# A change to a kernel

A Trainium2 kernel in raw Bass. Each change is traced through the code before it is run; then its result is given, and at the end why.

## The inputs

From the reference program:

~~~python
kernel_name = 'mk_adaln_d2_jaxref_r8_7abfa1'
~~~

The reference program's inputs, by name, type and shape:

~~~text
L0_attn_x: float32 [1, 1024, 256]
L0_attn_Wq: float32 [256, 256]
L0_attn_bq: float32 [256]
L0_attn_Wk: float32 [256, 256]
L0_attn_bk: float32 [256]
L0_attn_Wv: float32 [256, 256]
L0_attn_bv: float32 [256]
L0_attn_Wg: float32 [256, 256]
L0_attn_bg: float32 [256]
L0_attn_Wo: float32 [256, 256]
L0_attn_bo: float32 [256]
L0_ffn_gate_W_packed: int32 [2048, 128]
L0_ffn_gate_scales: float32 [2048, 8]
L0_ffn_up_W_packed: int32 [2048, 128]
L0_ffn_up_scales: float32 [2048, 8]
L0_ffn_down_W_packed: int32 [256, 1024]
L0_ffn_down_scales: float32 [256, 64]
L0_c: float32 [1, 256]
L0_wmod: float32 [256, 1536]
L1_attn_Wq: float32 [256, 256]
L1_attn_bq: float32 [256]
L1_attn_Wk: float32 [256, 256]
L1_attn_bk: float32 [256]
L1_attn_Wv: float32 [256, 256]
L1_attn_bv: float32 [256]
L1_attn_Wo: float32 [256, 256]
L1_attn_bo: float32 [256]
L1_ffn_ln1_w: float32 [256]
L1_ffn_ln2_w: float32 [256]
L1_ffn_Wq: float32 [256, 256]
L1_ffn_Wk: float32 [256, 256]
L1_ffn_Wv: float32 [256, 256]
L1_ffn_Wo: float32 [256, 256]
L1_ffn_A: float32 [256, 16]
L1_ffn_B: float32 [16, 1024]
L1_ffn_W_in_base: float32 [1024, 256]
L1_ffn_W_up_base: float32 [1024, 256]
L1_ffn_W_down: float32 [256, 1024]
L1_c: float32 [1, 256]
L1_wmod: float32 [256, 1536]
~~~

## The kernel

This version passes the check below. Parts that the changes do not touch are left out, as marked.

~~~python
from contextlib import ExitStack
import numpy as np
import concourse.bass as bass
from concourse import mybir
ALU = mybir.AluOpType
ACT = mybir.ActivationFunctionType
AX = mybir.AxisListType.X
F32 = mybir.dt.float32
F32R = mybir.dt.float32r
BF16 = mybir.dt.bfloat16
I32 = mybir.dt.int32
U16 = mybir.dt.uint16
P = 128
T = 1024
D = 256
H = 16
DH = D // H
NT = T // P
KC = D // P
HALF = 512
NH = T // HALF
CHUNK = 64
F0, F1 = 2048, 1024
FC = (F0 // P, F1 // P)
FC_BASE = (0, F0 // P)
R = 16
# ... lines 27 to 36 stand in the diff
def p2_cols(c, kt):
# ... lines 38 to 51 stand in the diff
        order.append((what, i, b, holder[b]))
# ... lines 53 to 75 stand in the diff
        for b in pending:
# ... lines 77 to 87 stand in the diff
ORDER = attention_order()
def build(nc, a, out):
    ctx = ExitStack()
    with ctx:
        def sb(name, shape, dt=F32):
            return ctx.enter_context(nc.sbuf_tensor(name, shape, dt))
        def sem(name):
            return ctx.enter_context(nc.semaphore(name))
        def overlay(*groups):
            made, most, size = [], 0, {F32: 4, F32R: 4, I32: 4, BF16: 2, U16: 2}
            for group in groups:
                with ExitStack() as e:
                    made.append([e.enter_context(nc.sbuf_tensor(*x)) for x in group])
                most = max(most, sum(int(np.prod(x[1][1:])) * size[x[2]] for x in group))
# ... lines 102 to 109 left out
        h_hi = sb("h_hi", [P, KC, T], F32R)
        h_lo = sb("h_lo", [P, KC, T], F32R)
# ... lines 112 to 117 left out
        (wmod0, raw0), (wmod1,), (parts, vp), (b_hi, m_hi) = overlay(
            [("wmod0", [P, KC, 1536], F32), ("raw0", [P, 5, KC, D], F32)],
            [("wmod1", [P, KC, 1536], F32)],
            [("parts", [P, 2, 3, T], BF16), ("vp", [P, NT, H, 32], F32)],
# ... lines 122 to 124 left out
        (packed, wf_hi, wf_lo, wd, nib, sgn, dbl, r16, gl, it, it_hi, it_lo), _l0, (nat,), (qr, kr) = overlay(
            [(pk, [P, 3 * F0], I32), ("wf_hi", [P, 2, 6 * P], F32R), ("wf_lo", [P, 2, 6 * P], F32R),
             ("wd", [P, 2, 6 * P], F32), ("nib", [P, 2, 3 * P], U16), ("sgn", [P, 2, 3 * P], U16),
             ("dbl", [P, 2, 3 * P], BF16), ("r16", [P, 3 * P], U16), ("gl", [P, 2, HALF], F32),
             ("it", [P, 2, HALF], F32), ("it_hi", [P, 2, HALF], F32R), ("it_lo", [P, 2, HALF], F32R)],
# ... lines 130 to 132 left out
            [("qr", [P, H, T], BF16), ("kr", [P, H, T], BF16)])
        _, v1, g, qT, cum, km = _l0
        (qk,), (pt,), (parts3,) = overlay([("qk", [P, NT, 2 * D], F32)], [("pt", [P, 4, 2, HALF], F32)],
                                          [("parts3", [P, 2, 3, T], BF16)])
        part_sets = [[parts[:, 0], parts[:, 1], other[:, 0], other[:, 1]] for other in (parts2, parts3)]
        t1 = sb("t1", [P, 2, HALF])
        t2 = sb("t2", [P, 2, HALF])
        osb = t1
# ... lines 141 to 159 left out
        rs = sb("rs", [P, NT])
        ss = sb("ss", [P, NT])
        ident = sb("ident", [P, P])
        identb = sb("identb", [P, P], BF16)
        ones = sb("ones", [P, P])
        bd = sb("bd", [P, VW])
# ... lines 166 to 175 stand in the diff
        a_rep = sb("a_rep", [P, KC, 96])
        a_hi = sb("a_hi", [P, KC, 96], F32R)
        a_lo = sb("a_lo", [P, KC, 96], F32R)
        woa = sb("woa", [P, KC, 96])
        b_raw = sb("b_raw", [P, F1])
        psum = ctx.enter_context(nc.psum_tensor("psum", [P, 8, HALF], F32))
        bank = [psum[:, i, :] for i in range(8)]
        scr = nc.dram_tensor("parts_scratch", [4, P, 3, T], BF16, kind="Internal").ap()
        names = """ld_x ld_vec ld_wmod0 ld_wmod0b ld_raw0 ld_bias ld_rope ld_packed ld_scales ld_wmod1
# ... lines 185 to 189 left out
            pj vj qk_b v_b g_b rp_t1 rp_t2 rp_add el_ex el_f sg
            q_t q_e kv kmd cu oc cd cr ca att_w
            att_t at_e wo_m ysem bt x_upd
            qt sp_h sp_r sp_m sp_l pw qr_ld0 qr_ld1 qr_ld2 qr_ld3 vp_e
            p1_s p1_mx m_max m_step m_t m_c m_ld0 m_ld1 s2 ex pv ob ot at_r
            u_t ss_ok ss_ve ss_sd ss_rs dg rb_m rb_ok a_f a_hi_s woa_m woa_ok ab
            z_m z_ok ha_m mm_f mm_h mm_ok bst h_f h_hi_s h_ok fs
            dq w_sc wf_t wf_h wf_l g_m u_m gl_s it_s it_h it_l fdn out_done""".split()
        names += [f"nat{i}" for i in range(FC[1])]
        S = {n: sem(n) for n in names}
        block = ctx.enter_context(nc.Block())
        @block.sync
        def _(sp):
            def load(dst, src, s):
                sp.dma_start(dst, src).then_inc(S[s], 16)
# ... lines 205 to 238 left out
            sp.wait_ge(S["b_zero"], 1)
            for i in range(3):
                load(b_raw[32 * i:32 * i + R, :], a["L1_ffn_B"], "ld_b")
            sp.wait_ge(S["mod_mm"], 2)
            load(wmod1[:, :, :], a["L1_wmod"].rearrange("(c p) n -> p c n", p=P), "ld_wmod1")
            sp.wait_ge(S["wt_t"], 9)
            for i, n in enumerate("qkvo"):
                load(raw[:, i], a[f"L1_ffn_W{n}"].rearrange("(o p) k -> p o k", p=P), "ld_raw2")
            def spread(l, dt):
                for is_k in range(2):
                    w2 = 2 * dt + is_k
                    sp.wait_ge(S["sp_l"], 2 * (4 * l + w2 + 1))
                    sp.dma_start(scr[w2], part_sets[l][w2][:, :, :]).then_inc(S["pw"], 16)
                for four in range(2):
                    for is_k, (dst, order) in enumerate([(qr, (0, 1, 0, 1, 0, 2)), (kr, (1, 1, 2, 2, 0, 1))]):
                        w2 = 2 * dt + is_k
                        if four == 0:
                            sp.wait_ge(S["pw"], 16 * (4 * l + 2 * dt + 2))
                        for slot, part in enumerate(order):
# ... lines 258 to 275 stand in the diff
                         a[f"L1_ffn_{n}"][f * P:(f + 1) * P, :], f"nat{f}")
                load(nat[:, 2 * F0 + f * D:2 * F0 + (f + 1) * D].rearrange("p (o k) -> p o k", o=KC),
                     a["L1_ffn_W_down"][:, f * P:(f + 1) * P].rearrange("(o p) k -> p o k", p=P), f"nat{f}")
            xout = out.rearrange("o (t p) d -> p (o t) d", p=P)
            for v in range(4):
                sp.wait_ge(S["x_upd"], 12 + v + 1)
                sp.dma_start(xout[:, 2 * v:2 * v + 2, :], x[:, 2 * v:2 * v + 2, :]).then_inc(S["out_done"], 16)
            sp.wait_ge(S["out_done"], 64)
        @block.tensor
        def _(pe):
            def mm3(dst, st_hi, st_lo, mv_hi, mv_lo, first, last):
                pe.matmul(dst, st_hi, mv_hi, start=first, stop=False)
                pe.matmul(dst, st_hi, mv_lo, start=False, stop=False)
                return pe.matmul(dst, st_lo, mv_hi, start=False, stop=last)
            def weight(i, src, split_before=0):
# ... lines 291 to 293 left out
                for kc in range(KC):
                    for o in range(KC):
                        m = pe.transpose(b[:, kc * D + o * P:kc * D + (o + 1) * P],
                                         src[:, o, kc * P:(kc + 1) * P], ident[:, :])
                m.then_inc(S["wt_t"], 1)
            def layer_norm(n):
                for u in range(4):
                    half, dt = divmod(u, 2)
# ... lines 302 to 308 left out
            def token_major(t, dst, c0, c1):
                for kc in range(KC):
                    m = mm3(dst, h_hi[:, kc, t * P:(t + 1) * P], h_lo[:, kc, t * P:(t + 1) * P],
                            w_hi[:, kc, c0:c1], w_lo[:, kc, c0:c1], kc == 0, kc == KC - 1)
                return m
            def attention_transposes(k):
                for u in range(4):
                    half, dt = divmod(u, 2)
# ... lines 317 to 321 left out
            def out_projection(k):
                for u in range(4):
                    half, dt = divmod(u, 2)
                    pe.wait_ge(S["at_e"], 4 * k + 2 * half + 2)
                    for kc in range(KC):
                        m = pe.matmul(bank[2 + u][:, :], woT[k][:, kc, dt * P:(dt + 1) * P],
                                      attT[k][:, kc, half * HALF:(half + 1) * HALF],
                                      start=kc == 0, stop=kc == KC - 1)
# ... lines 330 to 340 left out
            def mlp_weights(f, i):
                n = FC_BASE[f] + i
                if f == 0:
                    pe.wait_ge(S["w_sc"], i + 1)
                    src = [wd[:, i % 2, m * D:(m + 1) * D].rearrange("p (c k) -> p c k", c=2) for m in range(3)]
                else:
                    pe.wait_ge(S[f"nat{i}"], 48)
                    src = [nat[:, m * F0 + i * D:m * F0 + (i + 1) * D].rearrange("p (c k) -> p c k", c=2)
                           for m in range(3)]
                if n:
                    pe.wait_ge(S["wf_l"], 2 * n)
                for m in range(2):
                    for c in range(2):
                        q = pe.transpose(bank[6][:, (2 * m + c) * P:(2 * m + c + 1) * P], src[m][:, c, :], ident[:, :])
                q.then_inc(S["wf_t"], 1)
                for c in range(2):
                    q = pe.transpose(bank[7][:, c * P:(c + 1) * P], src[2][:, c, :], ident[:, :])
                q.then_inc(S["wf_t"], 1)
            def mlp_in(f, n):
                i, half = divmod(n, 2)
# ... lines 361 to 363 left out
                    pe.wait_ge(S["wf_l"], 2 * (FC_BASE[f] + i + 1))
                if N:
                    pe.wait_ge(S["gl_s"], N)
                tok = slice(half * HALF, (half + 1) * HALF)
                for kc in range(KC):
                    w = slice(kc * P, (kc + 1) * P)
# ... lines 370 to 375 stand in the diff
                if N:
                    pe.wait_ge(S["it_s"], N)
                for kc in range(KC):
                    w = slice(2 * P + kc * P, 2 * P + (kc + 1) * P)
                    m = mm3(bank[5][:, :], wf_hi[:, b, w], wf_lo[:, b, w], h_hi[:, kc, tok], h_lo[:, kc, tok],
                            kc == 0, kc == KC - 1)
                m.then_inc(S["u_m"], 1)
            def mlp_down(f, n):
                i, half = divmod(n, 2)
# ... lines 385 to 387 left out
                for dt in range(KC):
                    w = slice(4 * P + dt * P, 4 * P + (dt + 1) * P)
                    m = mm3(bank[2 * half + dt][:, :], wf_hi[:, b, w], wf_lo[:, b, w],
                            it_hi[:, N % 2, :], it_lo[:, N % 2, :], i == 0, i == FC[f] - 1)
                m.then_inc(S["fdn"], 1)
            def mlp(f):
                units = 2 * FC[f]
                for n in range(units + 1):
# ... lines 396 to 399 left out
                    if n % 2 == 0 and n // 2 + 1 < FC[f]:
                        mlp_weights(f, n // 2 + 1)
# ... lines 402 to 404 left out
            def modulation(wmod, l, b, j):
                for kc in range(KC):
                    m = pe.matmul(bank[b][:, j:j + 1], wmod[:, kc, j * P:(j + 1) * P], silc[:, l, kc:kc + 1],
                                  start=kc == 0, stop=kc == KC - 1)
# ... lines 409 to 423 left out
            for t in range(NT):
# ... lines 425 to 431 left out
                token_major(t, bank[5 + 2 * (t % 2)][:, :], 512, 1024).then_inc(S["vj"], 1)
# ... lines 433 to 443 left out
            def kv_chunk(c):
                t, r = divmod(c, 2)
                rows = slice(CHUNK * r, CHUNK * (r + 1))
# ... lines 447 to 455 left out
            def out_chunk(c):
                t, r = divmod(c, 2)
                rows = slice(CHUNK * r, CHUNK * (r + 1))
# ... lines 459 to 489 left out
            for i in range(2):
                pe.wait_ge(S["at_e"], i + 1)
# ... lines 492 to 497 left out
            mlp_weights(0, 0)
# ... lines 499 to 513 left out
            for t in range(NT):
# ... lines 515 to 519 left out
                token_major(t, bank[5 + 2 * (t % 2)][:, 0:D], 512, 768).then_inc(S["vj"], 1)
            pe.wait_ge(S["ln_f"], 12)
            for w in range(8):
# ... lines 523 to 529 left out
                m.then_inc(S["qt"], 1)
            def attention(l):
                pe.wait_ge(S["sp_r"], 8 * l + 8)
                pe.wait_ge(S["vp_e"], 8 * l + 8)
                pe.wait_ge(S["kr_ones"], 1)
                pe.wait_ge(S["const_ok"], 1)
                def bank_free(before):
                    if before is None:
# ... lines 538 to 555 stand in the diff
                        m = pe.matmul(b[:, 0:w], qr[0:PARTS_ROWS, h, qt * P:(qt + 1) * P],
                                      kr[0:PARTS_ROWS, h, ch * HALF:ch * HALF + w], start=True, stop=not diag)
                        if diag:
# ... lines 559 to 595 stand in the diff
                                          start=kt == 0, stop=kt == 4 * c + 3)
                        m.then_inc(S["pv"], 1)
                    elif what == "out":
                        n = 8 * l + i
                        pe.wait_ge(S["ob"], n + 1)
                        bank_free(at[1])
# ... lines 602 to 608 stand in the diff
            for i in range(2):
                pe.wait_ge(S["at_e"], 4 + i + 1)
                weight(9 + i, raw[:, i])
            out_projection(1)
            pe.wait_ge(S["wt_lo"], 9)
            update(2)
            weight(11, raw[:, 2])
            pe.wait_ge(S["a_rep_ok"], 2)
            for kc in range(KC):
                for o in range(KC):
                    m = pe.matmul(bank[1][:, kc * 96:(kc + 1) * 96], raw[:, 3, o, kc * P:(kc + 1) * P],
# ... lines 620 to 633 left out
            for half in range(2):
                pe.wait_ge(S["dg"], 4 * half + 4)
                pe.matmul(bank[4 + half][:, :], ones[:, :], t1[:, half, :], start=True, stop=True
                          ).then_inc(S["rb_m"], 1)
            for w in range(8):
# ... lines 639 to 642 left out
                tok = slice(half * HALF, (half + 1) * HALF)
                for kc in range(KC):
                    c0 = is_k * D + dt * P
                    m = mm3(bank[w % 4][:, :], w_hi[:, kc, c0:c0 + P], w_lo[:, kc, c0:c0 + P],
                            h_hi[:, kc, tok], h_lo[:, kc, tok], kc == 0, kc == KC - 1)
                m.then_inc(S["qt"], 1)
            pe.wait_ge(S["rb_ok"], 2)
            for t in range(NT):
                if t >= 2:
                    pe.wait_ge(S["vp_e"], 8 + t - 1)
# ... lines 653 to 676 stand in the diff
        def _(act):
            def weight_hi(i, dst, off):
                act.wait_ge(S["wt_t"], i + 1)
                act.copy(dst[:, :, off:off + D], bank[WT_BANK[i]][:, :].rearrange("p (c k) -> p c k", c=KC)
                         ).then_inc(S["wt_hi"], 1)
            def layer_norm_std(n):
                act.wait_ge(S["ln_ve"], n + 1)
                act.activation(sd[:, :], ve[:, :], ACT.Sqrt).then_inc(S["ln_sd"], 1)
            def layer_norm_mod(n):
                l, second = divmod(n, 2)
                act.wait_ge(S["mod_ok"], (1, 2, 3, 3)[n])
                for u in range(4):
                    half, dt = divmod(u, 2)
                    act.wait_ge(S["ln_t"], 4 * n + u + 1)
                    act.activation(hT[:, dt, half * HALF:(half + 1) * HALF], bank[u][:, :], ACT.Identity,
                                   scale=onep[:, l, 6 * second + 2 + dt:6 * second + 3 + dt],
                                   bias=mod[:, l, 6 * second + dt:6 * second + dt + 1]).then_inc(S["ln_f"], 1)
            def attention_out(k):
                for u in range(4):
                    half, dt = divmod(u, 2)
                    act.wait_ge(S["att_t"], 4 * k + u + 1)
                    b, dst = bank[(6, 7, 0, 1)[u]], attT[k][:, dt, half * HALF:(half + 1) * HALF]
                    if k == 1:
                        q = act.activation(dst, b[:, :], ACT.Identity, bias=vec[:, 3, dt:dt + 1])
                    else:
                        q = act.copy(dst, b[:, :])
                    q.then_inc(S["at_e"], 1)
            def projected(k):
                act.wait_ge(S["mod_ok"], k + 2)
                for u in range(4):
                    half, dt = divmod(u, 2)
                    act.wait_ge(S["wo_m"], 4 * k + u + 1)
                    act.activation(y[:, dt, half * HALF:(half + 1) * HALF], bank[2 + u][:, :], ACT.Identity,
                                   scale=gate[:, k, 4 + dt:5 + dt], bias=gbo[:, k, dt:dt + 1]).then_inc(S["ysem"], 1)
            def v_copy(l):
                for t in range(NT):
                    act.wait_ge(S["vj"], 8 * (l + 1) + t + 1)
                    if l == 0 and t == 0:
                        act.wait_ge(S["vp_ones"], 1)
                    act.copy(vp[:, t, :, 0:DH], bank[5 + 2 * (t % 2)][:, 0:D].rearrange("p (h d) -> p h d", h=H)
                             ).then_inc(S["vp_e"], 1)
            def split(l):
                def middle(w):
                    act.wait_ge(S["sp_r"], 8 * l + w + 1)
                    n, half = divmod(w, 2)
                    act.copy(part_sets[l][n][:, (1, 2)[n % 2], half * HALF:(half + 1) * HALF], rest[:, w % 2, :]
                             ).then_inc(S["sp_m"], 1)
                for w in range(9):
                    if w < 8:
                        n, half = divmod(w, 2)
                        act.wait_ge(S["qt"], 8 * l + w + 1)
                        if l == 1:
                            act.wait_ge(S["pw"], 16 * (n + 1))
                        act.copy(part_sets[l][n][:, (0, 1)[n % 2], half * HALF:(half + 1) * HALF], bank[w % 4][:, :]
                                 ).then_inc(S["sp_h"], 1)
                    if w >= 1:
                        middle(w - 1)
# ... lines 734 to 742 stand in the diff
                        b = 4 + 2 * at[0]
# ... lines 744 to 759 stand in the diff
            def mlp_weights_hi(f, i):
                n = FC_BASE[f] + i
                if n >= 2:
                    act.wait_ge(S["fdn"], 2 * (n - 1))
                for k, (b, c0, c1) in enumerate([(6, 0, 512), (7, 512, 768)]):
                    act.wait_ge(S["wf_t"], 2 * n + k + 1)
                    act.copy(wf_hi[:, i % 2, c0:c1], bank[b][:, 0:c1 - c0]).then_inc(S["wf_h"], 1)
            def mlp(f, func):
                units = 2 * FC[f]
                for n in range(units + 1):
                    N = 2 * FC_BASE[f] + n
                    if n < units:
# ... lines 772 to 778 left out
                        act.copy(it_hi[:, N % 2, :], it[:, N % 2, :]).then_inc(S["it_h"], 1)
                    if n % 2 == 0 and n // 2 + 1 < FC[f]:
                        mlp_weights_hi(f, n // 2 + 1)
            act.wait_ge(S["vec_t"], 1)
            act.copy(vec[:, :, :], bank[4][:, 0:7 * KC].rearrange("p (i c) -> p i c", c=KC)).then_inc(S["vec_ok"], 1)
# ... lines 784 to 790 left out
            for t in range(NT):
                act.wait_ge(S["rp_add"], t + 1)
                act.activation(t1[:, t % 2, :], qk[:, t, :], ACT.Exp, bias=minus1[:, :]).then_inc(S["el_ex"], 1)
            act.wait_ge(S["g_b"], 8)
            act.activation(g[:, :, :], g[:, :, :], ACT.Sigmoid).then_inc(S["sg"], 1)
            for t in range(NT):
                act.wait_ge(S["q_t"], t + 1)
                act.copy(qT[:, :, t * P:(t + 1) * P], bank[t % 2][:, 0:D].rearrange("p (c k) -> p c k", c=KC)
                         ).then_inc(S["q_e"], 1)
            attention_out(0)
# ... lines 801 to 803 left out
            mlp_weights_hi(0, 0)
# ... lines 805 to 810 left out
            for u in range(4):
                half, dt = divmod(u, 2)
                act.activation(y[:, dt, half * HALF:(half + 1) * HALF], bank[u][:, :], ACT.Identity,
# ... lines 814 to 818 left out
            attention(0)
            attention_out(1)
# ... lines 821 to 825 left out
            act.copy(woa[:, :, :], bank[1][:, 0:192].rearrange("p (c k) -> p c k", c=KC)).then_inc(S["woa_ok"], 1)
            layer_norm_std(3)
            layer_norm_mod(3)
            for t in range(NT):
# ... lines 830 to 832 left out
                act.activation(t2[:, t % 2, 0:D], bank[4 + t // 2][:, (t % 2) * D:(t % 2 + 1) * D], ACT.Square,
# ... lines 834 to 836 left out
            for half in range(2):
                act.wait_ge(S["rb_m"], half + 1)
                act.copy(rb[:, half * HALF:(half + 1) * HALF], bank[4 + half][:, :]).then_inc(S["rb_ok"], 1)
            for u in range(4):
                half, dt = divmod(u, 2)
                act.wait_ge(S["a_f"], u + 1)
# ... lines 843 to 858 stand in the diff
                act.wait_ge(S["fs"], u + 1)
                act.activation(y[:, dt, half * HALF:(half + 1) * HALF], hT[:, dt, half * HALF:(half + 1) * HALF],
                               ACT.Identity, scale=gate[:, 1, 10 + dt:11 + dt]).then_inc(S["ysem"], 1)
        @block.vector
        def _(ve_):
            dve = ve_
# ... lines 865 to 887 left out
            def halves(n):
                for u in range(5):
                    if u < 4:
                        half, dt = divmod(u, 2)
                        dve.wait_ge(S["ln_f"], 4 * n + u + 1)
                        tok = slice(half * HALF, (half + 1) * HALF)
                        dve.tensor_copy(h_hi[:, dt, tok], hT[:, dt, tok]).then_inc(S["ln_hi"], 1)
                    if u >= 1:
                        half, dt = divmod(u - 1, 2)
                        dve.wait_ge(S["ln_hi"], 4 * n + u)
                        tok = slice(half * HALF, (half + 1) * HALF)
                        dve.tensor_tensor(h_lo[:, dt, tok], hT[:, dt, tok], h_hi[:, dt, tok].bitcast(F32),
# ... lines 900 to 924 left out
            def pairs(ap, l, i):
                if l == 0:
                    return ap.rearrange("p (h j two) -> p h j two", h=2 * H, two=2)[:, :, :, i]
                return ap.rearrange("p (h two j) -> p h two j", h=2 * H, two=2)[:, :, i, :]
            def rope_cos(l, t):
# ... lines 930 to 932 left out
                dve.tensor_tensor(t1[:, t % 2, :].rearrange("p (h d) -> p h d", d=DH),
                                  qk[:, t, :].rearrange("p (h d) -> p h d", d=DH),
                                  rope_c[:, l, t, :].unsqueeze(1).to_broadcast([P, 2 * H, DH]), ALU.mult
                                  ).then_inc(S["rp_t1"], 1)
            def rope_add(l, t):
                dve.wait_ge(S["rp_t1"], 8 * l + t + 1)
                dve.wait_ge(S["rp_t2"], 8 * l + t + 1)
                dve.scalar_tensor_tensor(qk[:, t, :], t1[:, t % 2, :], 1.0 - l, t2[:, t % 2, :], ALU.add, ALU.add
# ... lines 941 to 951 left out
            def split(l):
                for w in range(9):
                    if w < 8:
                        n, half = divmod(w, 2)
# ... lines 956 to 958 left out
                        dve.tensor_tensor(rest[:, w % 2, :], bank[w % 4][:, :],
                                          part_sets[l][n][:, (0, 1)[n % 2], half * HALF:(half + 1) * HALF], ALU.subtract
                                          ).then_inc(S["sp_r"], 1)
                    if w >= 1:
                        n, half = divmod(w - 1, 2)
                        tok = slice(half * HALF, (half + 1) * HALF)
                        dve.wait_ge(S["sp_m"], 8 * l + w)
                        dve.tensor_tensor(part_sets[l][n][:, (2, 0)[n % 2], tok], rest[:, (w - 1) % 2, :],
                                          part_sets[l][n][:, (1, 2)[n % 2], tok], ALU.subtract).then_inc(S["sp_l"], 1)
# ... lines 968 to 987 stand in the diff
                            dve.wait_ge(S["att_w"], 8 + n)
                        b = bank[at[0]][:, :].rearrange("p (t h d) -> p t h d", t=4, h=4)
                        dve.reciprocal(rd[:, :, :], b[:, :, :, DH]).then_inc(S["at_r"], 1)
                        dve.wait_ge(S["at_r"], n + 1)
                        dve.tensor_tensor(att[:, 4 * c:4 * c + 4, 4 * gp * DH:4 * (gp + 1) * DH].rearrange(
                            "p t (h d) -> p t h d", h=4), b[:, :, :, 0:DH],
                            rd[:, :, :].unsqueeze(3).to_broadcast([P, 4, 4, DH]), ALU.mult).then_inc(S["att_w"], 1)
# ... lines 995 to 1022 left out
            def mlp_weights_lo(f, i):
                n = FC_BASE[f] + i
                if n >= 2:
                    dve.wait_ge(S["fdn"], 2 * (n - 1))
                for k, (b, c0, c1) in enumerate([(6, 0, 512), (7, 512, 768)]):
                    dve.wait_ge(S["wf_h"], 2 * n + k + 1)
                    dve.tensor_tensor(wf_lo[:, i % 2, c0:c1], bank[b][:, 0:c1 - c0],
                                      wf_hi[:, i % 2, c0:c1].bitcast(F32), ALU.subtract).then_inc(S["wf_l"], 1)
            def mlp(f):
                units = 2 * FC[f]
                for n in range(units):
                    N = 2 * FC_BASE[f] + n
                    dve.wait_ge(S["gl_s"], N + 1)
                    dve.wait_ge(S["u_m"], N + 1)
                    if N >= 2:
                        dve.wait_ge(S["it_l"], N - 1)
                    dve.tensor_tensor(it[:, N % 2, :], bank[5][:, :], gl[:, N % 2, :], ALU.mult).then_inc(S["it_s"], 1)
                    if n % 2 == 0 and n // 2 + 1 < FC[f]:
# ... lines 1041 to 1047 stand in the diff
            layer_norm(0)
            modulation_first()
            for i in range(4):
                weight_lo(i, i, i * D)
            halves(0)
            dve.wait_ge(S["ld_bias"], 96)
            dve.wait_ge(S["ld_rope"], 32)
            dve.memset(v1[:, :, :, P:VW], 1.0)
            def elu_add(t):
                dve.wait_ge(S["el_ex"], t + 1)
                dve.scalar_tensor_tensor(qk[:, t, :], t1[:, t % 2, :], 1.0, qk[:, t, :], ALU.min, ALU.max
                                         ).then_inc(S["el_f"], 1)
            for s in range(NT + 2):
# ... lines 1061 to 1066 left out
                if s < NT:
                    dve.wait_ge(S["vj"], s + 1)
# ... lines 1069 to 1134 left out
            mlp_weights_lo(0, 0)
# ... lines 1136 to 1150 left out
            attention(0)
# ... lines 1152 to 1161 left out
            for t in range(NT):
                dve.tensor_scalar(t1[:, t // 4, (t % 4) * P:(t % 4 + 1) * P], ident[:, :], rs[:, t:t + 1], None, ALU.mult
                                  ).then_inc(S["dg"], 1)
            def scaled(w, f_sem, hi_sem, ok_sem, ok_base):
                for u in range(5):
                    if u < 4:
                        half, dt = divmod(u, 2)
                        tok = slice(half * HALF, (half + 1) * HALF)
# ... lines 1170 to 1172 left out
                        dve.scalar_tensor_tensor(t2[:, u % 2, :], hT[:, dt, tok], vec[:, w, dt:dt + 1], rb[:, tok],
                                                 ALU.mult, ALU.mult).then_inc(S[f_sem], 1)
                    if u >= 1:
                        half, dt = divmod(u - 1, 2)
                        tok = slice(half * HALF, (half + 1) * HALF)
                        dve.wait_ge(S[hi_sem], u)
                        dve.tensor_tensor(h_lo[:, dt, tok], t2[:, (u - 1) % 2, :], h_hi[:, dt, tok].bitcast(F32),
# ... lines 1180 to 1186 stand in the diff
            dve.wait_ge(S["ab"], 1)
# ... lines 1188 to 1209 stand in the diff
                half, dt = divmod(u, 2)
                tok = slice(half * HALF, (half + 1) * HALF)
                dve.tensor_tensor(hT[:, dt, tok], bank[u][:, :], hT[:, dt, tok], ALU.add).then_inc(S["fs"], 1)
            update(3)
        @block.gpsimd
        def _(pool):
# ... lines 1216 to 1238 left out
            def rope_sin(l, t):
# ... lines 1240 to 1242 left out
                for i in range(2):
                    if l == 0:
                        v = [z.rearrange("p (h j two) -> p h two j", h=2 * H, two=2) for z in (t2[:, t % 2, :], qk[:, t, :])]
                        s = rope_s[:, l, t, :].rearrange("p (j two) -> p two j", two=2)[:, i, :]
                    else:
                        v = [z.rearrange("p (h two j) -> p h two j", h=2 * H, two=2) for z in (t2[:, t % 2, :], qk[:, t, :])]
                        s = rope_s[:, l, t, :].rearrange("p (two j) -> p two j", two=2)[:, i, :]
                    q = pool.tensor_tensor(v[0][:, :, i, :], v[1][:, :, 1 - i, :],
                                           s.unsqueeze(1).to_broadcast([P, 2 * H, DH // 2]), ALU.mult)
# ... lines 1252 to 1291 left out
            mlp(0)
            for t in range(NT):
                rope_sin(1, t)
            pool.wait_ge(S["rp_t2"], 16)
            pool.memset(kr[PARTS_ROWS:PARTS_ROWS + 3, :, :].bitcast(F32),
                        float(np.array([0xBF80BF80], np.uint32).view(np.float32)[0])).then_inc(S["kr_ones"], 1)
# ... lines 1298 to 1307 stand in the diff
                        pool.tensor_scalar(m3[:, b, 0, :], m8[:, b, :], 1.0, None, ALU.mult).then_inc(S["m_step"], 1)
                        pool.wait_ge(S["m_step"], 4 * n + 1)
                        pool.tensor_tensor(mr[:, :], m8[:, b, :], m3[:, b, 0, :], ALU.subtract).then_inc(S["m_step"], 1)
                        pool.wait_ge(S["m_step"], 4 * n + 2)
                        pool.tensor_scalar(m3[:, b, 1, :], mr[:, :], 1.0, None, ALU.mult).then_inc(S["m_step"], 1)
                        pool.wait_ge(S["m_step"], 4 * n + 3)
                        pool.tensor_tensor(m3[:, b, 2, :], mr[:, :], m3[:, b, 1, :], ALU.subtract
                                           ).then_inc(S["m_step"], 1)
            attention(0)
            attention(1)
# ... lines 1318 to 1352 left out
~~~

## The check

Each version is built for the chip and then run in the instruction-level simulator with its race detector on. The run must end, and the outputs must be finite and agree with the reference within bounds. A version can fail by a data race, a semaphore race, a deadlock, NaN or inf, wrong values, a read of memory that it has not written, or a refusal by the build. The simulator fills memory that was never written with NaN and refuses most reads of bytes that still belong to an earlier tile.

## Change 1, to the kernel above

~~~diff
--- before.py
+++ after.py
@@ -27,10 +27,13 @@
 VW = P + 8
 PARTS_ROWS = 96
 NEG = -1.0e30
-P1 = [(qt, ch) for qt in range(NT) for ch in range(qt // 4 + 1)]
-P2 = [(c, kt) for c in range(NH) for kt in range(4 * c + 4)]
 GROUPS = H // 4
-P1_AHEAD = 56
+QT = HALF // P
+P1 = [(c, h, qt, ch) for c in range(NH) for h in range(H) for qt in range(QT * c, QT * c + QT) for ch in range(c + 1)]
+UNITS = NH * H
+P2 = [(c, g, kt) for c in range(NH) for g in range(GROUPS) for kt in range(QT * c + QT)]
+BLOCKS = NH * GROUPS
+P1_AHEAD = 28
 ROWMAX_LAG = 6
 def p1_width(qt, ch):
     return min(HALF, (qt + 1) * P - ch * HALF)
@@ -38,14 +41,17 @@
     q0 = max(kt * P, c * HALF)
     return q0, (c + 1) * HALF - q0
 def is_diag(c, kt):
-    return kt // 4 == c
+    return kt // QT == c
+def unit_end(u):
+    return sum(1 for c, h, _, _ in P1 if H * c + h <= u)
+def block_end(b):
+    return sum(1 for c, g, _ in P2 if GROUPS * c + g <= b)
 WT_BANK = (6, 7, 6, 7, 6, 6, 7, 0, 1, 6, 7, 0)
 KV_BANK = (2, 3, 6)
 RING = 3
 def attention_order():
-    order, done, used = [], 0, 0
+    order, done, used, maxima = [], 0, 0, 0
     holder = [None] * RING
-    total = H * len(P1)
     def in_ring(what, i):
         nonlocal used
         b = used % RING
@@ -53,23 +59,22 @@
         holder[b] = (what, i)
         used += 1
     def chunks(n):
-        nonlocal done
+        nonlocal done, maxima
         for _ in range(n):
-            if done < total:
+            if done < len(P1):
                 in_ring("max", done)
                 done += 1
-                if done % len(P1) == ROWMAX_LAG and done > len(P1):
-                    in_ring("rowmax", done // len(P1) - 1)
-                if done == total:
-                    in_ring("rowmax", H - 1)
+            while maxima < UNITS and (done >= unit_end(maxima) + ROWMAX_LAG or done == len(P1)):
+                in_ring("rowmax", maxima)
+                maxima += 1
     chunks(P1_AHEAD)
-    steps = GROUPS * len(P2)
+    steps = len(P2)
     pending = []
     for i in range(steps + 1):
         for pair in range(2):
             if i < steps:
                 order.append(("score", i, pair))
-            chunks(1)
+            chunks(2 if pair == 0 and i < block_end(GROUPS - 1) else 1)
             if i >= 1:
                 order.append(("value", i - 1, pair))
             chunks(1)
@@ -77,11 +82,10 @@
             in_ring("out", b)
         pending = []
         if i >= 1:
-            g, s = divmod(i - 1, len(P2))
-            c, kt = P2[s]
-            if kt == 4 * c + 3:
-                order.append(("copy", 2 * g + c))
-                pending = [2 * g + c]
+            c, g, kt = P2[i - 1]
+            if kt == QT * c + QT - 1:
+                order.append(("copy", GROUPS * c + g))
+                pending = [GROUPS * c + g]
     for b in pending:
         in_ring("out", b)
     return order
@@ -166,10 +170,10 @@
         minus1 = sb("minus1", [P, 1])
         tri = sb("tri", [P, P], BF16)
         rc = sb("rc", [P, 2, 2, 8])
-        mx = sb("mx", [P, 2, NT, 2])
-        m8 = sb("m8", [P, 2, NT])
-        mr = sb("mr", [P, NT])
-        m3 = sb("m3", [P, 2, 3, NT], BF16)
+        mx = sb("mx", [P, NH, 2, QT, 2])
+        m8 = sb("m8", [P, 2, QT])
+        mr = sb("mr", [P, QT])
+        m3 = sb("m3", [P, 2, 3, QT], BF16)
         m3T = sb("m3T", [P, 2, P], BF16)
         rd = sb("rd", [P, 4, 4])
         a_nat = sb("a_nat", [P, KC, R])
@@ -258,18 +262,18 @@
                             sp.dma_start(dst[DH * slot:DH * (slot + 1), 8 * dt + 4 * four:8 * dt + 4 * four + 4, :],
                                          scr[w2, 4 * DH * four:4 * DH * (four + 1), part, :].rearrange(
                                              "(h d) t -> d h t", d=DH)).then_inc(S[f"qr_ld{2 * dt + four}"], 16)
-            def row_max(l, h):
-                n = H * l + h
-                sp.wait_ge(S["m_c"], n + 1)
-                sp.dma_start(qr[PARTS_ROWS:PARTS_ROWS + 3, h, :], m3T[0:3 * NT, h % 2, :]
-                             ).then_inc(S[f"m_ld{h % 2}"], 16)
+            def row_max(l, u):
+                c, h = divmod(u, H)
+                sp.wait_ge(S["m_c"], UNITS * l + u + 1)
+                sp.dma_start(qr[PARTS_ROWS:PARTS_ROWS + 3, h, c * HALF:(c + 1) * HALF], m3T[0:3 * QT, u % 2, :]
+                             ).then_inc(S[f"m_ld{u % 2}"], 16)
             for l in range(2):
                 for dt in range(2):
                     spread(l, dt)
-                for h in range(H):
-                    row_max(l, h)
-            sp.wait_ge(S["s2"], 2 * 2 * GROUPS * len(P2))
-            sp.wait_ge(S["p1_s"], 2 * H * len(P1))
+                for u in range(UNITS):
+                    row_max(l, u)
+            sp.wait_ge(S["s2"], 2 * 2 * len(P2))
+            sp.wait_ge(S["p1_s"], 2 * len(P1))
             for f in range(FC[1]):
                 for m, n in enumerate(["W_in_base", "W_up_base"]):
                     load(nat[:, m * F0 + f * D:m * F0 + (f + 1) * D],
@@ -370,6 +374,8 @@
                     m = mm3(bank[4][:, :], wf_hi[:, b, w], wf_lo[:, b, w], h_hi[:, kc, tok], h_lo[:, kc, tok],
                             kc == 0, kc == KC - 1 and f == 0)
                 if f == 1:
+                    if i == 0:
+                        pe.wait_ge(S["mm_ok"], half + 1)
                     m = pe.matmul(bank[4][:, :], b_hi[0:96, i * P:(i + 1) * P], m_hi[0:96, tok],
                                   start=False, stop=True)
                 m.then_inc(S["g_m"], 1)
@@ -538,18 +544,17 @@
                         return
                     what, i = before
                     if what == "max":
-                        pe.wait_ge(S["p1_mx"], H * len(P1) * l + i + 1)
+                        pe.wait_ge(S["p1_mx"], len(P1) * l + i + 1)
                     elif what == "rowmax":
-                        pe.wait_ge(S["m_c"], H * l + i + 1)
+                        pe.wait_ge(S["m_c"], UNITS * l + i + 1)
                     else:
                         pe.wait_ge(S["att_w"], 8 * (l + 1) + i + 1)
                 for what, i, *at in ORDER:
                     if what == "max":
-                        n = H * len(P1) * l + i
-                        h, (qt, ch) = i // len(P1), P1[i % len(P1)]
+                        c, h, qt, ch = P1[i]
                         w = p1_width(qt, ch)
-                        diag = ch == qt // 4
-                        if i % (4 * len(P1)) == 0:
+                        diag = ch == qt // QT
+                        if c == 0 and qt == 0 and h % 4 == 0:
                             pe.wait_ge(S[f"qr_ld{h // 4}"], 16 * 12 * (l + 1))
                         bank_free(at[1])
                         b = bank[at[0]]
@@ -559,37 +564,36 @@
                             m = pe.matmul(b[:, w - P:w], identb[:, :], tri[:, :], start=False, stop=True)
                         m.then_inc(S["p1_s"], 1)
                     elif what == "rowmax":
-                        n = H * l + i
+                        n = UNITS * l + i
                         pe.wait_ge(S["m_step"], 4 * n + 4)
                         bank_free(at[1])
-                        pe.transpose(bank[at[0]][:, :].bitcast(BF16)[0:3 * NT, 0:P],
+                        pe.transpose(bank[at[0]][:, :].bitcast(BF16)[0:3 * QT, 0:P],
                                      m3[:, i % 2, :, :].rearrange("p a b -> p (a b)"), identb[:, :]
                                      ).then_inc(S["m_t"], 1)
                     elif what == "score":
-                        gp, s = divmod(i, len(P2))
-                        n = 2 * (GROUPS * len(P2) * l + i) + at[0]
-                        q0, w = p2_cols(*P2[s])
-                        kt = P2[s][1]
+                        c, gp, kt = P2[i]
+                        n = 2 * (len(P2) * l + i) + at[0]
+                        q0, w = p2_cols(c, kt)
                         for j in range(2):
                             h = 4 * gp + 2 * at[0] + j
-                            if s == 0:
-                                pe.wait_ge(S[f"m_ld{h % 2}"], 16 * (8 * l + h // 2 + 1))
+                            if kt == 0:
+                                u = H * c + h
+                                pe.wait_ge(S[f"m_ld{u % 2}"], 16 * (UNITS // 2 * l + u // 2 + 1))
                             if j == 0 and 2 * i + at[0] >= 2:
                                 pe.wait_ge(S["ex"], n - 1)
                             m = pe.matmul(bank[4 + 2 * at[0] + j][:, 0:w], kr[0:PARTS_ROWS + 3, h, kt * P:(kt + 1) * P],
-                                          qr[0:PARTS_ROWS + 3, h, q0:q0 + w], start=True, stop=not is_diag(*P2[s]))
-                            if is_diag(*P2[s]):
+                                          qr[0:PARTS_ROWS + 3, h, q0:q0 + w], start=True, stop=not is_diag(c, kt))
+                            if is_diag(c, kt):
                                 m = pe.matmul(bank[4 + 2 * at[0] + j][:, 0:P], tri[:, :], identb[:, :],
                                               start=False, stop=True)
                         m.then_inc(S["s2"], 1)
                     elif what == "value":
-                        gp, s = divmod(i, len(P2))
-                        n = 2 * (GROUPS * len(P2) * l + i) + at[0]
-                        c, kt = P2[s]
+                        c, gp, kt = P2[i]
+                        n = 2 * (len(P2) * l + i) + at[0]
                         q0, w = p2_cols(c, kt)
                         pe.wait_ge(S["ex"], n + 1)
-                        if kt == 0 and 8 * l + 2 * gp + c:
-                            pe.wait_ge(S["ob"], 8 * l + 2 * gp + c)
+                        if kt == 0 and BLOCKS * l + GROUPS * c + gp:
+                            pe.wait_ge(S["ob"], BLOCKS * l + GROUPS * c + gp)
                         for j in range(2 * at[0], 2 * at[0] + 2):
                             m = pe.matmul(bank[3][32 * j:32 * j + 32, q0 - c * HALF:q0 - c * HALF + w],
                                           vp[:, kt, 4 * gp + j, :], pt[:, n % 4, j % 2, 0:w],
@@ -602,7 +606,7 @@
                         for j in range(4):
                             m = pe.transpose(bank[at[0]][:, j * P:(j + 1) * P], osb[:, n % 2, j * P:(j + 1) * P], ident[:, :])
                         m.then_inc(S["ot"], 1)
-                pe.wait_ge(S["p1_mx"], H * len(P1) * (l + 1))
+                pe.wait_ge(S["p1_mx"], len(P1) * (l + 1))
             attention(0)
             attention_transposes(1)
             pe.wait_ge(S["ld_raw2"], 64)
@@ -653,24 +657,24 @@
                 token_major(t, bank[5 + 2 * (t % 2)][:, 0:D], 512, 768).then_inc(S["vj"], 1)
             attention(1)
             attention_transposes(2)
+            pe.wait_ge(S["at_e"], 10)
+            mlp_weights(1, 0)
+            pe.wait_ge(S["at_e"], 12)
+            pe.wait_ge(S["ab"], 2)
+            for half in range(2):
+                pe.wait_ge(S["h_ok"], 2 * half + 2)
+                tok = slice(half * HALF, (half + 1) * HALF)
+                for kc in range(KC):
+                    m = mm3(bank[half][0:96, :], a_hi[:, kc, :], a_lo[:, kc, :], h_hi[:, kc, tok], h_lo[:, kc, tok],
+                            kc == 0, kc == KC - 1)
+                m.then_inc(S["ha_m"], 1)
             for half in range(2):
                 pe.wait_ge(S["at_e"], 8 + 2 * half + 2)
                 for kc in range(KC):
                     m = pe.matmul(bank[2 + half][0:96, :], woa[:, kc, :],
                                   attT[2][:, kc, half * HALF:(half + 1) * HALF], start=kc == 0, stop=kc == KC - 1)
                 m.then_inc(S["z_m"], 1)
-            pe.wait_ge(S["ab"], 2)
-            for half in range(2):
-                pe.wait_ge(S["h_ok"], 2 * half + 2)
-                tok = slice(half * HALF, (half + 1) * HALF)
-                for kc in range(KC):
-                    m = mm3(bank[4 + half][0:96, :], a_hi[:, kc, :], a_lo[:, kc, :], h_hi[:, kc, tok], h_lo[:, kc, tok],
-                            kc == 0, kc == KC - 1)
-                m.then_inc(S["ha_m"], 1)
-            pe.wait_ge(S["mm_ok"], 2)
             pe.wait_ge(S["bst"], 2)
-            pe.wait_ge(S["at_e"], 12)
-            mlp_weights(1, 0)
             mlp(1)
             update(3)
         @block.scalar
@@ -734,9 +738,8 @@
             def attention(l):
                 for what, i, *at in ORDER:
                     if what == "score":
-                        gp, s = divmod(i, len(P2))
-                        n = 2 * (GROUPS * len(P2) * l + i) + at[0]
-                        w = p2_cols(*P2[s])[1]
+                        n = 2 * (len(P2) * l + i) + at[0]
+                        w = p2_cols(P2[i][0], P2[i][2])[1]
                         act.wait_ge(S["s2"], n + 1)
                         if n >= 4:
                             act.wait_ge(S["pv"], n - 3)
@@ -744,16 +747,15 @@
                         act.activation(pt[:, n % 4, :, 0:w], psum[:, b:b + 2, 0:w], ACT.Exp, scale=0.25
                                        ).then_inc(S["ex"], 1)
                     elif what == "rowmax":
-                        n = H * l + i
+                        n = UNITS * l + i
                         act.wait_ge(S["m_t"], n + 1)
                         if n >= 2:
                             act.wait_ge(S[f"m_ld{i % 2}"], 16 * (n // 2))
-                        act.copy(m3T[0:3 * NT, i % 2, :], bank[at[0]][:, :].bitcast(BF16)[0:3 * NT, 0:P]
+                        act.copy(m3T[0:3 * QT, i % 2, :], bank[at[0]][:, :].bitcast(BF16)[0:3 * QT, 0:P]
                                  ).then_inc(S["m_c"], 1)
                     elif what == "copy":
                         n = 8 * l + i
-                        gp, c = divmod(i, 2)
-                        act.wait_ge(S["pv"], 2 * (GROUPS * len(P2) * l + gp * len(P2) + (4 if c == 0 else 12)))
+                        act.wait_ge(S["pv"], 2 * (len(P2) * l + block_end(i)))
                         if n >= 2:
                             act.wait_ge(S["ot"], n - 1)
                         act.copy(osb[:, n % 2, :], bank[3][:, :]).then_inc(S["ob"], 1)
@@ -843,16 +845,17 @@
                 act.copy(h_hi[:, dt, half * HALF:(half + 1) * HALF], t2[:, u % 2, :]).then_inc(S["a_hi_s"], 1)
             split(1)
             v_copy(1)
-            attention(1)
-            attention_out(2)
+            act.wait_ge(S["vj"], 24)
             for u in range(4):
                 half, dt = divmod(u, 2)
                 act.wait_ge(S["h_f"], u + 1)
                 act.copy(h_hi[:, dt, half * HALF:(half + 1) * HALF], t2[:, u % 2, :]).then_inc(S["h_hi_s"], 1)
+            attention(1)
+            attention_out(2)
+            mlp_weights_hi(1, 0)
             for half in range(2):
                 act.wait_ge(S["z_m"], half + 1)
                 act.activation(t1[0:96, half, :], bank[2 + half][0:96, :], ACT.Tanh).then_inc(S["z_ok"], 1)
-            mlp_weights_hi(1, 0)
             mlp(1, ACT.Silu)
             for u in range(4):
                 half, dt = divmod(u, 2)
@@ -968,20 +971,23 @@
             def attention(l):
                 for what, i, *at in ORDER:
                     if what == "max":
-                        n = H * len(P1) * l + i
-                        h, (qt, ch) = i // len(P1), P1[i % len(P1)]
+                        n = len(P1) * l + i
+                        c, h, qt, ch = P1[i]
+                        u = H * c + h
+                        un = UNITS * l + u
                         dve.wait_ge(S["p1_s"], n + 1)
-                        if i % len(P1) == 0 and H * l + h >= 2:
-                            dve.wait_ge(S["m_max"], H * l + h - 1)
-                        dve.tensor_reduce(mx[:, h % 2, qt, ch:ch + 1], bank[at[0]][:, 0:p1_width(qt, ch)], AX, ALU.max
-                                          ).then_inc(S["p1_mx"], 1)
-                        if i % len(P1) == len(P1) - 1:
+                        if qt == QT * c and ch == 0 and un >= 2:
+                            dve.wait_ge(S["m_max"], un - 1)
+                        dve.tensor_reduce(mx[:, c, u % 2, qt - QT * c, ch:ch + 1], bank[at[0]][:, 0:p1_width(qt, ch)],
+                                          AX, ALU.max).then_inc(S["p1_mx"], 1)
+                        if i + 1 == unit_end(u):
                             dve.wait_ge(S["p1_mx"], n + 1)
-                            if H * l + h >= 2:
-                                dve.wait_ge(S["m_step"], 4 * (H * l + h - 1))
-                            dve.tensor_reduce(m8[:, h % 2, :], mx[:, h % 2, :, :], AX, ALU.max).then_inc(S["m_max"], 1)
+                            if un >= 2:
+                                dve.wait_ge(S["m_step"], 4 * (un - 1))
+                            dve.tensor_reduce(m8[:, u % 2, :], mx[:, c, u % 2, :, :], AX, ALU.max
+                                              ).then_inc(S["m_max"], 1)
                     elif what == "out":
-                        gp, c = divmod(i, 2)
+                        c, gp = divmod(i, GROUPS)
                         n = 8 * l + i
                         dve.wait_ge(S["ot"], n + 1)
                         if n:
@@ -1041,7 +1047,7 @@
                         mlp_weights_lo(f, n // 2 + 1)
                     if f == 0 and n // 2 + 2 < FC[f]:
                         (dequantise_bits, dequantise_value)[n % 2](n // 2 + 2)
-            dve.memset(mx[:, :, :, :], -3.0e38)
+            dve.memset(mx[:, :, :, :, :], -3.0e38)
             dve.memset(ones[:, :], 1.0)
             for t0 in range(0, NT, 2):
                 layer_norm_stats(0, t0)
@@ -1180,7 +1186,7 @@
                                           ALU.subtract).then_inc(S[ok_sem], 1)
             scaled(5, "a_f", "a_hi_s", "ln_hl", 12)
             split(1)
-            attention(1)
+            dve.wait_ge(S["vj"], 24)
             scaled(6, "h_f", "h_hi_s", "h_ok", 0)
             dve.wait_ge(S["a_rep_ok"], 2)
             dve.tensor_copy(a_hi[:, :, :], a_rep[:, :, :]).then_inc(S["ab"], 1)
@@ -1188,22 +1194,24 @@
             dve.tensor_tensor(a_lo[:, :, :], a_rep[:, :, :], a_hi[:, :, :].bitcast(F32), ALU.subtract
                               ).then_inc(S["ab"], 1)
             dve.wait_ge(S["ld_b"], 48)
+            dve.wait_ge(S["pw"], 16 * 8)
             dve.tensor_copy(b_hi[0:96, :], b_raw[0:96, :]).then_inc(S["bst"], 1)
             dve.wait_ge(S["bst"], 1)
             dve.tensor_tensor(b_hi[32:64, :], b_raw[32:64, :], b_hi[32:64, :].bitcast(F32), ALU.subtract
                               ).then_inc(S["bst"], 1)
+            attention(1)
+            mlp_weights_lo(1, 0)
             for half in range(2):
-                tok = slice(half * HALF, (half + 1) * HALF)
                 dve.wait_ge(S["ha_m"], half + 1)
                 dve.wait_ge(S["z_ok"], half + 1)
-                dve.scalar_tensor_tensor(t2[0:96, half, :], t1[0:96, half, :], 0.1, bank[4 + half][0:96, :],
+                dve.scalar_tensor_tensor(t2[0:96, half, :], t1[0:96, half, :], 0.1, bank[half][0:96, :],
                                          ALU.mult, ALU.mult).then_inc(S["mm_f"], 1)
                 dve.wait_ge(S["mm_f"], half + 1)
+                tok = slice(half * HALF, (half + 1) * HALF)
                 dve.tensor_copy(m_hi[0:96, tok], t2[0:96, half, :]).then_inc(S["mm_h"], 1)
                 dve.wait_ge(S["mm_h"], half + 1)
                 dve.tensor_tensor(m_hi[64:96, tok], t2[64:96, half, :], m_hi[64:96, tok].bitcast(F32), ALU.subtract
                                   ).then_inc(S["mm_ok"], 1)
-            mlp_weights_lo(1, 0)
             mlp(1)
             dve.wait_ge(S["fdn"], 2 * (FC[0] + FC[1]))
             for u in range(4):
@@ -1298,10 +1306,10 @@
             pool.wait_ge(S["kr_ones"], 1)
             def attention(l):
                 for what, i, *at in ORDER:
-                    if what == "max" and i % len(P1) == len(P1) - 1:
-                        h = i // len(P1)
-                        n = H * l + h
-                        b = h % 2
+                    if what == "max" and i + 1 == unit_end(H * P1[i][0] + P1[i][1]):
+                        u = H * P1[i][0] + P1[i][1]
+                        n = UNITS * l + u
+                        b = u % 2
                         pool.wait_ge(S["m_max"], n + 1)
                         if n >= 2:
                             pool.wait_ge(S["m_t"], n - 1)
~~~

### Trace

1. The diff, hunk by hunk.
   - Constants: P1 becomes (c,h,qt,ch), P2 (c,g,kt), 32 units, 8 blocks, P1_AHEAD 28.
   - attention_order: new pacing, rowmax per unit, block = 4c+g.
   - Buffers: mx [P,2,2,4,2], m8, mr and m3 narrowed to QT=4.
   - SP: row_max per unit into half of qr rows 96:99; s2 and p1_s totals.
   - PE: mm_ok wait moved into mlp_in; attention reindexed; tail reordered, ha in banks 0/1.
   - ACT: attention reindexed; h_hi copies before attention(1); mlp_weights_hi(1,0) before Tanh.
   - DVE: attention reindexed; 5-index memset; scaled(6), a_hi/a_lo, b_hi before attention(1) with vj 24 and pw 128; mlp_weights_lo moved up.
   - Pool: unit-end condition.

2. Counts. len(P1) = 16·4 + 16·8 = 192 and len(P2) = 4·4 + 4·8 = 48. The old totals were 16·12 = 192 and 4·12 = 48. SP's final waits are s2 ≥ 192 and p1_s ≥ 384, both exactly the increments of two layers.

3. Is each rowmax in ORDER before the score that needs it? Unit ends are 4(u+1) for u<16, then 64+8(u-15). After 28 maxes, rowmax(u) is out for 4(u+1)+6 ≤ 28, so u ≤ 4; step 0 needs 0..3. Steps below block_end(3)=16 add 5 maxes. At i=4, 48 are done and unit 7 needs 38. At i=8, 68 against 54; i=12, 88 against 70; i=16 (c=1), 108 against 96+6=102. Then 4 per step: i=24, 140 against 134; i=32, 172 against 166; i=40 all 192 are done and the `done == len(P1)` arm has flushed unit 31. None is late.

4. Can the short units of c=0 deadlock DVE, Pool and PE? PE's rowmax(u) waits `m_step` 4n+4, with maxes issued only up to index 4u+9, the second max of unit u+2. DVE at the start of unit u+2 waits m_max ≥ u+1, which its own unit u gave. At the end of unit u+1 it waits m_step 4u, Pool's unit u-1. Pool for unit u waits m_t ≥ u-1, the transpose of unit u-2, earlier in ORDER. Each chain goes backwards. For c=1, units are longer and the gaps wider.

5. Slots. m8[u%2] is rewritten after m_step 4(un-1), so Pool has ended un-2. m3[b] is rewritten after m_t n-1. mx[:, c, u%2] is DVE's own, with `m_max` un-1 at `qt == QT*c and ch == 0`. For c=0 the ch=1 cells hold the -3e38 memset, never overwritten because c=1 has its own plane; the reduction over two columns is right. The p1_mx n+1 wait precedes the m8 reduction.

6. Is the memset over five indices legal? The partition dimension leaves four free dimensions, and the operand layout is 4-D beyond the channel count; they are also contiguous. No limit is exceeded.

7. Row-max layout. m3[:, b] flattens to 12 columns a·4+q; the transpose gives 12 partitions × 128 bf16, an even count. m3T[0:12] has 1536 elements and the destination is 3×512, so row a, column 128q+p matches. Columns c·HALF fit `qr[..., q0:q0+w]`, which stays in its half, so c=1 writes do not meet c=0 score reads.

8. Two DMAs on one m_ld semaphore? ACT waits `m_ld{i%2}` ≥ 16·(n//2) before the next copy to that slot, so the earlier DMA has landed before SP can issue another on it. PE waits 16·(16l+u//2+1): unit 31 of layer 1 gives 512, which is 32 DMAs. At the first wait, l=0,u=0, it is 16. No mixed fill.

9. P1 reads of qr. The condition `c == 0 and qt == 0 and h % 4 == 0` meets each qr_ld group once at its first head, with 192(l+1). c=1 units come later on PE.

10. Values and blocks. At kt=0 PE waits ob ≥ 8l+4c+gp, the preceding block's copy of bank 3. ACT's copy waits pv 2(48l+block_end(i)): block 0 gives 8, block 4 gives 48, block 7 gives 96, one increment per value pair. DVE's `c, gp = divmod(i, GROUPS)` agrees with `GROUPS * c + g`. The waits of attention_transposes are left out; a threshold on att_w that served half 0 in the old order had to reach block 7 of 8, and the new order has all c=0 done by 4.

11. Moved scaled(6): do h_hi/h_lo still have readers? Both ACT and DVE wait vj 24, the last token_major; the qk projections precede it on PE, and MATMULs complete in program order. ACT's t2 reads were covered by a_hi_s. osb is t1, not t2, so attention(1) does not touch scaled(6)'s temporary. Layer 1's v_copy precedes the new ACT wait, so vp_e progress that PE needs is not blocked. ACT waits h_f from DVE and DVE waits h_hi_s from ACT, interleaved per u as in the first use.

12. b_hi lies in the overlay with parts. It is written before attention(1) now. b_hi is 4096 B per partition and parts 2·3·1024·2 = 12288 B at the group's start, so vp beyond it is not reached. DVE waits `pw` 16·8 = 128, all eight stores to scr, which cover the DMA reads of parts. Does this stall? Those stores need sp_l (ended in split(1)) and SP being past layer 0's row_max, which attention(0) feeds. SP is free to arrive. m_hi is still written after attention(1). The a_rep_ok 2 value was already waited by PE for woa.

13. The tail. mlp_weights(1,0) writes banks 6 and 7 after at_e 10, when ACT has read units 0 and 1 there. ha goes to banks 0/1 after at_e 12, closing units 2 and 3. z in banks 2/3 follows; ring and accumulator readers have ended by then. nat0 loads wait on the final s2 and p1_s, so qr/kr are dead.

14. The removed `mm_ok` 2 wait had also guarded m_hi and the ha bank reads. m_hi is covered by the i == 0 waits, 1 then 2. mlp_down(1,0) writes banks 0 and 1, and DVE reads bank 1 at half=1. Does anything order them? mlp_down uses it_hi/it_lo, made from `it`, which DVE writes only after both halves' mm_f waits, in its own order. ACT makes it_hi after it, with it_h; PE's exact wait is in lines 385 to 387, left out, but it must cover that same product. z reads are covered via z_ok.

15. Deadlock in the tail? ACT's mlp_weights_hi needs wf_t, issued before ha and z. DVE's lo needs wf_h, then ha_m and z_ok. PE's mlp_in waits wf_l and mm_ok, all fed by instructions already issued. bst 2 was reached before attention(1). The chain advances.

16. Weighing. No fault is found. The riskiest new access is the early b_hi write over parts, closed by `dve.wait_ge(S["pw"], 16 * 8)`; next is the ha result in banks 0/1, closed by the DVE order of `it` after the mm_f waits. The remaining risk sits in left-out lines. The forecast is a pass.

Verdict before the run: it passes the check (chance of passing: 85 in 100).

### Result

The version passed the check.

## Why change 1 passed

A near version deadlocked:

~~~text
DeadlockException: Deadlock detected!
simulate(): machine quiescent with 29 timeline(s) still parked — deadlock:
  core 0 I-198: parked on SemWait { wait: SyncWait { sync_type: semaphore, id: 187, ant_name: Some("m_c"), wait_mode: sem_ge_imm, wait_value: Some(20), wait_reg: None }, receive_overhead_ns: 0 }
  core 0 I-2519: parked on SemWait { wait: SyncWait { sync_type: semaphore, id: 189, ant_name: Some("m_ld1"), wait_mode: sem_ge_imm, wait_value: Some(160), wait_reg: None }, receive_overhead_ns: 29 }
[cut]
~~~

From that version to this one:

~~~diff
--- before.py
+++ after.py
@@ -75,5 +75,5 @@
             if i < steps:
                 order.append(("score", i, pair))
-            chunks(1)
+            chunks(2 if pair == 0 and i < block_end(GROUPS - 1) else 1)
             if i >= 1:
                 order.append(("value", i - 1, pair))
~~~

PE takes ORDER in program order, and a `score` at kt == 0 waits on `m_ld` of its heads. If their `rowmax` stands later in ORDER, PE waits on itself. Short c=0 blocks (4 steps) are followed by c=1 units of 8 maxes each, so the tight spot is step i=16.

In the near version, each step adds 4 maxes: 28 + 64 = 92 before i=16. Pair 0 needs units 16 and 17, whose row maxima stand at 78 and 86. Two more chunks bring 94 before pair 1, which releases unit 18 (88 + 6 = 94) but not unit 19 (96 + 6 = 102). The score of unit 19 waits `16 * (UNITS // 2 * l + u // 2 + 1)` = 160 on `m_ld1`. SP waits `m_c` 20 for the same unit. The message prints exactly these two values.

`chunks(2 if pair == 0 and i < block_end(GROUPS - 1) else 1)` adds one max on each of 16 steps: 108 before i=16, against 102. Later, 140 meets 134 at i=24 and 172 meets 166 at i=32; by i=40 all 192 are done.

The rule, a producer issued before its waiting consumer on one in-order stream, comes from the code, and the message confirms it.

On a chip. No chip run of this version is shown, and a pass in the simulator leaves that open.

The trace in hindsight. The forecast was right. Step 3 decided it: it recounted the pacing at every block start and found 108 against 102 at i=16, the margin that the near version lacked. It did not quote the `chunks(2 ...)` line, and step 16 ranked the early `b_hi` write as riskiest, though the near run puts the narrow margin in ORDER. Steps 10 and 14 rested partly on left-out waits, in `attention_transposes` and `mlp_down`; step 12 on the unprinted declaration of `b_hi`. The pass settles those doubts for the simulator only.

To carry over. When a static issue order is regrouped so that later units need more work than earlier ones, count at each block boundary whether every producer stands before the consumer that waits on it, for each pair separately.
